# A change to a kernel

A Trainium2 kernel in raw Bass. Each change is traced through the code before it is run; then its result is given, and at the end why.

## The inputs

From the reference program:

~~~python
kernel_name = 'mk_gnn_ffn_d1_gnn_r8_321a0a'
~~~

The reference program's inputs, by name, type and shape:

~~~text
x: float32 [6250, 512]
src: int32 [106250]
dst: int32 [106250]
L0_gnn_W_self: float32 [512, 512]
L0_gnn_b_self: float32 [512]
L0_gnn_W_neigh: float32 [512, 512]
L0_gnn_gamma: float32 [512]
L0_gnn_beta: float32 [512]
L0_gnn_alpha: float32 []
L0_ffn_gate_weight: float32 [16, 512]
L0_ffn_w1: float32 [16, 256, 512]
L0_ffn_w2: float32 [16, 512, 256]
~~~

## The kernel

This version passes the check below. Parts that the changes do not touch are left out, as marked.

~~~python
import concourse.bass as bass
from concourse import mybir
from contextlib import ExitStack
P = 128
N, D, EXPERTS, FF = 6250, 512, 16, 256
EDGES = 106250
CHUNKS = D // P
TILES = -(-N // P)
TAIL = N - (TILES - 1) * P
HALF = 4
PARTS = -(-TILES // HALF)
UNROLL = 2 * HALF
ROUNDS = (TILES - 1) // UNROLL
GT = 4
GE_EDGES = GT * P
GROUPS = -(-EDGES // GE_EDGES)
GROUP_CHUNKS = -(-GROUPS // P)
STEPS = GROUPS + TILES
GRING = 4
BODY = 4
STEP_ROUNDS = STEPS // BODY
STEP_REST = STEPS - BODY * STEP_ROUNDS
HOTS = BODY
BANKS = 2
ZBITS = 18
LIST_AT = (2, 5, 10, 14)
HELD = 8
LIST_TILES = 16
SELF_AT = (17, 19, 21, 23, 25)
SLOTS = -(-2 * N // P) + EXPERTS
RING = 6
CAP = (TILES + 1) * P
DUMMY = EXPERTS * CAP
SCALE = 1024.0
TOP = 2.0 ** 13
EPS = 1e-5
CREDIT = UNROLL
STAGES = 4
assert STEP_REST == 1 and TILES == HALF * (PARTS - 1) + 1 and BODY == HALF
assert TILES == UNROLL * ROUNDS + 1 and SLOTS % RING == 0 and BODY * PARTS <= STEPS
def ready(i):
    return CREDIT + i + 1
def reuse(i, ring):
    return CREDIT - ring + i + 1
def masks(q, n):
    return HALF * q + n
class Count:
    def __init__(self, eng, sem, start):
        self.eng, self.sem, self.start, self.n = eng, sem, start, 0
    def link(self, ins):
        ins.then_inc(self.sem, 1)
        self.n += 1
        self.eng.wait_ge(self.sem, self.start + self.n)
def part_tiles(q):
    return range(HALF * q, min(HALF * (q + 1), TILES))
def rows_of(i):
    return TAIL if i == TILES - 1 else P
def build(nc, x, src, dst, w_self, b_self, w_neigh, gamma, beta, alpha, gate_t, w1_t, w2_t, out):
    f32, f16, bf16, i32 = mybir.dt.float32, mybir.dt.float16, mybir.dt.bfloat16, mybir.dt.int32
    ALU = mybir.AluOpType
    ACT = mybir.ActivationFunctionType
    X = mybir.AxisListType.X
    ds = bass.ds
    ctx = ExitStack()
    with ctx:
        def sem(name):
            return ctx.enter_context(nc.semaphore(name))
        def sems(name, n):
            return [sem(f"{name}{i}") for i in range(n)]
        def sb(name, shape, dt=f32):
            return ctx.enter_context(nc.sbuf_tensor(name, shape, dt))
        table = nc.dram_tensor("table", [N, 2 * D], f16).ap()
        x1_d = nc.dram_tensor("x1_d", [TILES * P, D], f32).ap()
        bucket = nc.dram_tensor("bucket", [DUMMY + P + 16 * GRING, 2 * D], f16).ap()
        slots = sb("slots", [P, TILES, D])
        slots16 = slots[:, :, :].bitcast(f16)
        xt = slots16.rearrange("p t (a c n) -> p t a c n", a=2, c=CHUNKS)
        wparts = sb("wparts", [P, 2, 2, CHUNKS, D], f16)
        wsp, wnp = wparts[:, 0, :, :, :], wparts[:, 1, :, :, :]
        gwp = sb("gwp", [P, 2, CHUNKS, EXPERTS], f16)
        gammab = sb("gammab", [P, D])
        betab = sb("betab", [P, D])
        alphab = sb("alphab", [P, 1])
        alpha_less = sb("alpha_less", [P, 1])
        ident = sb("ident", [P, P])
        identh = sb("identh", [P, P], f16)
        identb = sb("identb", [P, P], bf16)
        ones = sb("ones", [P, P])
        before = sb("before", [P, EXPERTS + 1])
        before16 = sb("before16", [P, P], bf16)
        ones16 = sb("ones16", [P, P], bf16)
        onesh = sb("onesh", [P, 1], f16)
        kilo = sb("kilo", [P, P], f16)
        bparts = sb("bparts", [P, D], f16)
        shift = sb("shift", [EXPERTS, EXPERTS + 1])
        iota_row = sb("iota_row", [P, P])
# ... lines 97 to 109 left out
        fix = sb("fix", [P, UNROLL])
        gs = sb("gs", [P, UNROLL])
        gb = sb("gb", [P, UNROLL])
        norm1 = sb("norm1", [P, 8])
        wmax = sb("wmax", [P, 3 + EXPERTS])
        wpow = sb("wpow", [4, 16])
        wscale = sb("wscale", [P, 9])
        WORK = 18320
        work = sb("work", [P, WORK])
        place = [0]
        def cut(words, start=None):
            if start is not None:
                place[0] = start
            a = place[0]
            place[0] += words
            assert place[0] <= WORK, place[0]
            return work[:, a:a + words]
        xin = cut(UNROLL * D, 0).rearrange("p (b n) -> p b n", b=UNROLL)
        xs = cut(HALF * D).rearrange("p (b n) -> p b n", b=HALF)
        tb = cut(HALF * D).bitcast(f16).rearrange("p (b n) -> p b n", b=HALF)
        RAW_AT = place[0]
        wst = cut((2 * D + EXPERTS) * CHUNKS)
        ws, wn, gw = (wst[:, a * CHUNKS:b * CHUNKS].rearrange("p (c n) -> p c n", c=CHUNKS)
                      for a, b in ((0, D), (D, 2 * D), (2 * D, 2 * D + EXPERTS)))
        bself = cut(D)
        TABLES = GROUPS * GT + (STEPS + 3) * GT + 2 * STEPS + GROUP_CHUNKS * P + TILES
        assert place[0] <= WORK - TABLES
        idx_all = cut(GROUPS * GT, WORK - TABLES).bitcast(i32)
        negd = cut((STEPS + 3) * GT)
        tilerow = cut(STEPS).bitcast(i32)
        grouprow = cut(STEPS).bitcast(i32)
        finrow = cut(GROUP_CHUNKS * P).bitcast(i32)
        turnrow = cut(TILES).bitcast(i32)
        mixw = sb("mixw", [P, 2, TILES, EXPERTS])
        scratch = slots[:, TILES - LIST_TILES:TILES, :].rearrange("p t n -> p (t n)")
        b_at = [0]
        def cut_b(words):
            b_at[0] += words
            return scratch[:, b_at[0] - words:b_at[0]]
# ... lines 149 to 161 left out
        fin = cut_b(GROUP_CHUNKS)
        bhi = cut_b(D // 2).bitcast(f16)
        blo = cut_b(D // 2).bitcast(f16)
        bsel = cut_b(2)
        assert b_at[0] <= LIST_TILES * D
        gath = cut(GRING * GT * D, 0).bitcast(f16).rearrange("p (g w n) -> p g w n", g=GRING, w=GT)
        gath_row = gath.rearrange("p g w n -> p (g w n)")
        hot = cut(HOTS * GT * P // 2).bitcast(f16).rearrange("p (h w n) -> p h w n", h=HOTS, w=GT)
        away = cut(2 * GT * P // 2).bitcast(f16).rearrange("p (h w n) -> p h w n", h=2, w=GT)
        xl = cut(2 * D).rearrange("p (b n) -> p b n", b=2)
        hb, ub, x2f = cut(D), cut(D), cut(D)
        stage = cut(CHUNKS * FF).rearrange("p (c n) -> p c n", c=CHUNKS)
        assert place[0] <= WORK - TABLES
        D_AT = CHUNKS * EXPERTS * FF
        x2t = cut(2 * D, D_AT).bitcast(f16).rearrange("p (b a c n) -> p b a c n", b=2, a=2, c=CHUNKS)
        GE = HALF * EXPERTS
        def small():
            return cut(GE).rearrange("p (b e) -> p b e", b=HALF)
# ... lines 180 to 184 left out
        run = cut((HALF + 1) * EXPERTS // 2).bitcast(bf16).rearrange("p (b e) -> p b e", b=HALF + 1)
        w1 = cut(CHUNKS * EXPERTS * FF, 0).bitcast(f16).rearrange("p (e c a n) -> p e c a n", e=EXPERTS, c=CHUNKS, a=2)
        hid = cut(RING * FF).rearrange("p (b n) -> p b n", b=RING)
        old = wparts[:, :, :, :, :].rearrange("p w a c n -> p (w a c n)")
        stage2 = old.bitcast(f32)[:, 0:STAGES * CHUNKS * FF].rearrange("p (b c n) -> p b c n", b=STAGES, c=CHUNKS)
        xft = old[:, 0:RING * 2 * D].rearrange("p (b a c n) -> p b a c n", b=RING, a=2, c=CHUNKS)
        sums = slots[:, TILES - HELD:TILES, :].rearrange("p t (h f) -> p (t h) f", f=FF)
        rowk = betab[0:1, 0:SLOTS].bitcast(i32)
# ... lines 193 to 201 left out
        ystack, ylow = cut(D // 2).bitcast(bf16), cut(D)
        STACKED = TILES * 8 * EXPERTS
        stack = old[:, 0:STACKED].bitcast(bf16).rearrange("p (t n) -> p t n", t=TILES)
        after = old[:, STACKED:STACKED + 4 * 448].bitcast(f32)
        diag = after[:, 0:512].rearrange("p (c e f) -> p c e f", c=2, e=EXPERTS)
        same = after[:, 512:768].rearrange("p (e f) -> p e f", e=EXPERTS)
        rep = after[0:EXPERTS, 768:896]
        zero = sb("zero", [P, D])
        y16 = mixw[0:EXPERTS, 1, :, :].rearrange("p t e -> p (t e)")[:, 0:D]
        ps = ctx.enter_context(nc.psum_tensor("ps", [P, 8, 512], f32))
        HBANK = 0
        def bank16(b, dt=f16):
            return ps[:, b, :].bitcast(dt)
        s_const, s_edge, s_pad = sem("s_const"), sem("s_edge"), sem("s_pad")
        s_wn, s_w = sem("s_wn"), sem("s_w")
        a_x, a_st = sems("a_x", UNROLL), sems("a_st", HALF)
        a_stat, a_xs, a_t, a_hi, a_lo, a_mm, a_zhi, a_z = [sem(f"a_{n}") for n in ("stat", "xs", "t", "hi", "lo", "mm", "zhi", "z")]
        b_cmp, b_cnt, b_later, b_jb, b_hit, b_fin, b_idx, b_rel, b_row, b_done = [
            sem(f"b_{n}") for n in ("cmp", "cnt", "later", "jb", "hit", "fin", "idx", "rel", "row", "done")]
        w_max, w_tr, w_diag, w_bc, w_scale, w_hi, w_lo = [sem(f"w_{n}") for n in
                                                          ("max", "tr", "diag", "bc", "scale", "hi", "lo")]
        v_max, v_hi, v_lo = [sem(f"v_{n}") for n in ("max", "hi", "lo")]
        v_ld, v_ld2 = sem("v_ld"), sems("v_ld2", STAGES)
        c_g = sems("c_g", GRING)
        c_step, c_away, c_hot, c_ev, c_mm, c_self = [sem(f"c_{n}") for n in ("step", "away", "hot", "ev", "mm", "self")]
        d_x, d_st = sems("d_res", 2), sems("d_st", 2)
        d_x1, d_x2, d_t2, d_xt = [sem(f"d_{n}") for n in ("x1", "x2", "t2", "xt")]
        d_lg, d_mask, d_pos, d_row = [sem(f"d_{n}") for n in ("lg", "mask", "pos", "row")]
        d_sc = [[sems(f"d_sc{par}{k}", HALF) for k in range(2)] for par in range(2)]
        e_cnt, e_n, e_base, e_reach, e_list, e_done, e_fill = [sem(f"e_{n}") for n in
                                                               ("cnt", "n", "base", "reach", "list", "done", "fill")]
        f_x = sems("f_x", RING)
        f_zero, f_mm, f_hid, f_acc = [sem(f"f_{n}") for n in
                                        ("zero", "mm", "hid", "acc")]
        g_w2 = sems("g_w2", 4)
        g_sum, g_diag, g_y, g_ys, g_rep, g_yst = [sem(f"g_{n}") for n in
                                                               ("sum", "diag", "y", "ys", "rep", "yst")]
        g_ex, g_exd, g_soft, g_mixw, g_rt, g_rts, g_o, g_x, g_out = [sem(f"g_{n}") for n in
                                                                     ("ex", "exd", "soft", "mixw", "rt", "rts", "o", "x", "out")]
        f_back = sem("f_back")
        v_link, r_link, k_link, p_link, q_link = sem("v_link"), sem("r_link"), sem("k_link"), sem("p_link"), sem("q_link")
        def rounds(eng, body):
            with eng.Fori(0, ROUNDS) as it:
                body(it, UNROLL, P)
            body(ROUNDS, 1, TAIL)
        LAST = PARTS - 1
        def scattered(eng):
            for par in range(2):
                for k in range(2):
                    for b in range(HALF):
                        eng.wait_ge(d_sc[par][k][b], 16 * (1 + len(range(HALF * par + b, TILES, UNROLL))))
        def steps(eng, body):
            for it in range(PARTS - 1):
                body(it, BODY, BODY)
            body(PARTS - 1, BODY, 1, rows=TAIL)
            with eng.Fori(PARTS, STEP_ROUNDS) as it:
                body(it, BODY, 0)
            body(STEP_ROUNDS, STEP_REST, 0)
        def chunks16(a, rows):
            return a.rearrange("p (a c n) -> p a c n", a=2, c=CHUNKS)[:, :, :, 0:rows]
        block = ctx.enter_context(nc.Block())
        @block.sync
        def _(sp):
# ... lines 265 to 274 left out
            for a, t in ((src, srci), (dst, dsti)):
                for lo, hi in ((0, half), (half, whole)):
                    sp.dma_start(t[lo:hi, GROUP_CHUNKS - 1, :],
                                 a[early + lo * GE_EDGES:early + hi * GE_EDGES].rearrange("(p e) -> p e", e=GE_EDGES)).then_inc(s_edge, 16)
                sp.dma_start(t[whole:whole + 1, GROUP_CHUNKS - 1, 0:rest],
                             a[early + whole * GE_EDGES:EDGES].rearrange("(p e) -> p e", p=1)).then_inc(s_edge, 16)
            def load_x(i):
                r = rows_of(i)
                if i >= UNROLL:
                    sp.wait_ge(a_xs, i - UNROLL + 1)
                sp.dma_start(xin[0:r, i % UNROLL, :], x[i * P:i * P + r, :]).then_inc(a_x[i % UNROLL], 16)
            def store_table(i):
                r = rows_of(i)
                sp.wait_ge(a_z, i + 1)
                sp.dma_start(table[i * P:i * P + r, :], tb[0:r, i % HALF, :]).then_inc(a_st[i % HALF], 16)
            for i in range(UNROLL):
                load_x(i)
            for i in range(TILES + 2):
                if i + UNROLL < TILES:
                    load_x(i + UNROLL)
                if i >= 2:
                    store_table(i - 2)
            def load_res(it, b, rows=P):
                sp.wait_ge(d_st[b % 2], 16 * (2 * it + b // 2 + 1))
                sp.nop(nofuse=True)
                sp.wait_ge(d_x2, HALF * it + b + 1)
                sp.dma_start(xl[0:rows, b % 2, :], x[ds((HALF * it + b) * P, rows), :]).then_inc(d_x[b % 2], 16)
            def load_w1(it, b):
                j = HALF * it + b
                sp.wait_ge(v_max, j + 1)
                sp.dma_start(stage[:, :, :].rearrange("p c n -> p (c n)"), w1_t[ds(j * P, P), :]).then_inc(v_ld, 16)
            def store_x1(it, b, rows=P):
                sp.wait_ge(d_x1, HALF * it + b + 1)
                sp.dma_start(x1_d[ds((HALF * it + b) * P, rows), :], xl[0:rows, b % 2, :]).then_inc(d_st[b % 2], 16)
            def gnn(it, maxima, then_tail=False):
                for b in range(HALF):
                    if b + 1 < HALF:
                        load_res(it, b + 1)
                    else:
                        load_res(it + 1, 0, TAIL if then_tail else P)
                    if maxima:
                        load_w1(it, b)
                    store_x1(it, b)
            sp.wait_ge(w_lo, 2)
            for b in range(HALF):
                sp.wait_ge(a_st[b], 16 * len(range(b, TILES, HALF)))
            load_res(0, 0)
            with sp.Fori(0, EXPERTS // HALF) as it:
# ... lines 323 to 336 left out
            sp.wait_ge(e_n, 1)
            zeros = zero[:, :].bitcast(f16)
            for e in range(EXPERTS):
                at = sp.value_load(fillrow[0:1, e:e + 1], min_val=e * CAP, max_val=e * CAP + N)
# ... lines 341 to 354 left out
            def store_out(it, n, rows):
                for b in range(n):
                    i = UNROLL * it + b
                    sp.wait_ge(g_x, ready(i))
                    sp.dma_start(out[ds(i * P, rows), :], slots[0:rows, ds(i, 1), :]).then_inc(g_out, 16)
# ... lines 360 to 362 left out
        def _(pool):
# ... lines 364 to 394 left out
            for n, s in enumerate(c_g):
                pool.dma_start(bucket[DUMMY + P + 16 * n:DUMMY + P + 16 * (n + 1), :],
                               zero[16 * n:16 * (n + 1), :].bitcast(f16)).then_inc(s, 16 * GT)
            for b in range(HALF):
                pool.wait_ge(a_st[b], 16 * len(range(b, TILES, HALF)))
            pool.wait_ge(b_done, 1)
            for s in c_g:
                pool.wait_ge(s, 16 * GT)
# ... lines 403 to 413 left out
            for n, done in enumerate(d_sc[0][0] + d_sc[0][1] + d_sc[1][0] + d_sc[1][1]):
                pool.dma_start(bucket[DUMMY + n * share:DUMMY + (n + 1) * share, :],
                               zero[n * share:(n + 1) * share, :].bitcast(f16)).then_inc(done, 16)
            for q in range(PARTS):
                pool.wait_ge(d_row, q + 1)
                pool.nop(nofuse=True)
                for i in part_tiles(q):
                    r, b = rows_of(i), i % HALF
                    for k, done in enumerate(d_sc[q % 2]):
                        pool.indirect_dma_start(
# ... lines 424 to 435 left out
        @block.scalar
        def _(act):
            act.sem_inc(g_rts, CREDIT)
            act.sem_inc(c_self, 2)
            act.sem_inc(f_hid, RING)
            act.dma_start(wn[:, :, :], w_neigh.rearrange("(c p) n -> p c n", p=P)).then_inc(s_wn, 16)
            for to, what in ((ws[:, :, :], w_self.rearrange("(c p) n -> p c n", p=P)),
                             (gw[:, :, :], gate_t.rearrange("(c p) n -> p c n", p=P)),
                             (bself[:, :], b_self.to_broadcast([P, D])), (alphab[:, :], alpha.to_broadcast([P, 1])),
                             (gammab[:, :], gamma.to_broadcast([P, D])), (betab[:, :], beta.to_broadcast([P, D]))):
                act.dma_start(to, what).then_inc(s_w, 16)
            def normal(i):
                r, b = rows_of(i), i % UNROLL
                act.wait_ge(a_stat, i // HALF + 1)
                if i >= HALF:
                    act.wait_ge(a_t, i - HALF + 1)
                act.activation(xs[0:r, i % HALF, :], xin[0:r, b, :], ACT.Identity, bias=gb[0:r, b:b + 1],
                               scale=gs[0:r, b:b + 1]).then_inc(a_xs, 1)
            def turned_high(i):
                r = rows_of(i)
                act.wait_ge(a_t, i + 1)
                if i >= HALF:
                    act.wait_ge(a_mm, i - HALF + 1)
                act.copy(xt[:, i, 0, :, 0:r], ps[:, i % 2, :].rearrange("p (c n) -> p c n", c=CHUNKS)[:, :, 0:r]
                         ).then_inc(a_hi, 1)
            def neigh_high(i):
                r = rows_of(i)
                act.wait_ge(a_mm, i + 1)
                if i >= HALF:
                    act.wait_ge(a_st[i % HALF], 16 * (i // HALF))
                act.activation(tb[0:r, i % HALF, 0:D], ps[0:r, 2 + i % 2, :], ACT.Copy, scale=2.0 ** -ZBITS).then_inc(a_zhi, 1)
            act.wait_ge(w_scale, 1)
            act.activation(wnp[:, 0, :, :], wn[:, :, :], ACT.Copy, scale=wscale[:, 0:1]).then_inc(w_hi, 1)
            normal(0)
            normal(1)
            for i in range(TILES):
                if i == TILES - LIST_TILES:
                    act.wait_ge(b_done, 1)
                turned_high(i)
                if i + 2 < TILES:
                    normal(i + 2)
                if i:
                    neigh_high(i - 1)
                if i == SELF_AT[2]:
                    act.wait_ge(w_scale, 2)
                    act.activation(wsp[:, 0, :, :], ws[:, :, :], ACT.Copy, scale=wscale[:, 1:2])
                    act.activation(gwp[:, 0, :, :], gw[:, :, :], ACT.Copy, scale=wscale[:, 2:3]).then_inc(w_hi, 1)
            neigh_high(TILES - 1)
            act.wait_ge(s_const, 2)
            act.wait_ge(b_done, 1)
            for b in range(HALF):
                act.wait_ge(a_st[b], 16 * len(range(b, TILES, HALF)))
            def distance(k, par):
                for w in range(GT):
                    last = act.activation(away[:, par, w, :], iota_row[:, :], ACT.Abs, bias=negd[:, ds(GT * k + w, 1)])
                last.then_inc(c_away, 1)
            def one_hots(k, slot):
                act.wait_ge(c_away, k + 1)
                act.wait_ge(c_step, k + 1)
                act.activation(hot[:, slot, :, :], away[:, slot % 2, :, :], ACT.Relu, bias=ones[:, 0:1],
                               scale=-1.0).then_inc(c_hot, 1)
            def take_self(i, b, rows):
                act.wait_ge(c_mm, i + 1)
                act.nop(nofuse=True)
                act.activation(slots[0:rows, ds(i, 1), :], ps[0:rows, 5 + b, :].unsqueeze(1), ACT.Copy,
                               scale=wscale[0:rows, 5:6]).then_inc(c_self, 1)
            def body(it, n, sides, rows=P):
                for s in range(n):
                    k = BODY * it + s
                    act.wait_ge(c_hot, k + 2)
                    distance(k + 3, (s + 3) % 2)
                    one_hots(k + 2, (s + 2) % HOTS)
                    if s < sides:
                        take_self(k, s % 2, rows)
# ... lines 510 to 517 left out
            def w1_high(e):
                act.wait_ge(v_ld2[e % STAGES], 16 * (e // STAGES + 1))
                act.activation(w1[:, e, :, 0, :], stage2[:, e % STAGES, :, :], ACT.Copy, scale=wscale[:, 3:4]).then_inc(v_hi, 1)
            for q in range(PARTS):
                for n, i in enumerate(part_tiles(q)):
                    r, b = rows_of(i), i % 2
                    act.wait_ge(d_t2, i + 1)
                    if i >= 2:
                        act.wait_ge(d_lg, i - 1)
                    act.copy(x2t[:, b, :, :, 0:r], chunks16(bank16(4 + b), r)).then_inc(d_xt, 1)
                    if n % 2 and 2 * q + n // 2 < EXPERTS:
                        w1_high(2 * q + n // 2)
            act.wait_ge(g_ex, 1)
            act.activation(top[:, 1, :], top[:, 1, :], ACT.Exp, scale=wscale[:, 6:7]).then_inc(g_exd, 1)
            act.wait_ge(e_cnt, 1)
            scattered(act)
            for b in range(2):
                act.wait_ge(d_st[b], 16 * (1 + len(range(b, TILES, 2))))
            def load_x1(i, rows):
                act.dma_start(slots[0:rows, ds(i, 1), :], x1_d[ds(i * P, rows), :].unsqueeze(1)).then_inc(f_back, 16)
            def hidden(it, loads):
                for b in range(RING):
                    k = RING * it + b
                    act.wait_ge(f_mm, RING + k + 1)
                    act.wait_ge(f_acc, k + 1)
                    act.activation(hid[:, b, :], ps[:, HBANK + b, 0:FF], ACT.Silu, scale=wscale[:, 7:8]).then_inc(f_hid, 1)
                    if loads:
                        load_x1(k, P)
# ... lines 546 to 556 left out
            def mix(it, n, rows):
                for b in range(n):
                    i = UNROLL * it + b
                    act.wait_ge(g_rt, ready(i))
                    act.wait_ge(g_o, reuse(i, 2))
                    act.copy(mixt[:, b % 2, 0:rows], ps[:, 1 + b % 2, 0:rows]).then_inc(g_rts, 1)
            rounds(act, mix)
        @block.tensor
        def _(pe):
# ... lines 566 to 569 left out
            def powers(n, cols, bank, turns):
                pe.wait_ge(w_max, turns)
                pe.transpose(ps[0:n, bank, 0:P], cols, ident[:, :]).then_inc(w_tr, 1)
                pe.wait_ge(w_diag, turns)
                pe.matmul(ps[:, bank, 256:256 + 2 * n], ones[0:n, :], wpow[0:n, 4:4 + 2 * n], start=True, stop=True).then_inc(w_bc, 1)
            def split_mm(to, left, right, n, start=True):
                last = None
                for c in range(n):
                    for a, w in ((0, 0), (0, 1), (1, 0)):
                        last = pe.matmul(to, left(a, c), right(w, c), start=start and c == 0 and a == 0 and w == 0,
                                         stop=c == n - 1 and a == 1)
                return last
            NJ = TILES - 1
            def count_passed():
                pe.wait_ge(b_cmp, 1)
                for c in range(GROUP_CHUNKS):
                    last = pe.matmul(ps[0:NJ, 6, 0:1], passed[:, c, :], ones[:, 0:1], start=c == 0,
                                     stop=c == GROUP_CHUNKS - 1)
                last.then_inc(b_cnt, 1)
                for c in range(GROUP_CHUNKS):
                    for w in range(GT):
                        last = pe.transpose(ps[:, 4 + c, w * P:(w + 1) * P], srcf[:, c, w * P:(w + 1) * P], ident[:, :])
                last.then_inc(b_idx, 1)
            def tiles_of_steps():
                pe.wait_ge(b_later, 1)
                pe.matmul(ps[:, 7, 0:STEPS], ones[0:NJ, :], later[0:NJ, :], start=True, stop=True).then_inc(b_jb, 1)
            def edges_of_steps(lo, hi):
                pe.wait_ge(b_hit, 1)
                for w in range(lo, hi):
                    for c in range(GROUP_CHUNKS):
                        last = pe.matmul(ps[:, 4 + w, 0:STEPS], dstf[:, c, w * P:(w + 1) * P], hit[:, c, :],
                                         start=c == 0, stop=c == GROUP_CHUNKS - 1)
                last.then_inc(b_rel, 1)
            def ends():
                pe.wait_ge(b_fin, 1)
                for c in range(GROUP_CHUNKS):
                    pe.matmul(ps[0:1, 4, c * P:(c + 1) * P], fin[:, c:c + 1], ident[:, :], start=True, stop=True)
                pe.matmul(ps[0:1, 4, 256:256 + NJ], turnat[0:NJ, :], ident[0:NJ, 0:NJ], start=True, stop=True).then_inc(b_row, 1)
            lists = {LIST_AT[0]: count_passed, LIST_AT[1]: tiles_of_steps, LIST_AT[2]: lambda: edges_of_steps(0, 2),
                     LIST_AT[2] + 1: lambda: edges_of_steps(2, 4), LIST_AT[3]: ends,
                     SELF_AT[1]: lambda: powers(2, wmax[:, 1:3], 7, 2)}
            def turn_x(i):
                r = rows_of(i)
                pe.wait_ge(a_xs, i + 1)
                if i >= 2:
                    pe.wait_ge(a_lo, i - 1)
                for c in range(CHUNKS):
                    last = pe.transpose(ps[:, i % 2, c * P:c * P + r], xs[0:r, i % HALF, c * P:(c + 1) * P], ident[0:r, 0:r])
                last.then_inc(a_t, 1)
            def project(i):
                r = rows_of(i)
                pe.wait_ge(a_lo, i + 1)
                if i >= 2:
                    pe.wait_ge(a_z, i - 1)
                split_mm(ps[0:r, 2 + i % 2, :], lambda a, c: xt[:, i, a, c, 0:r], lambda w, c: wnp[:, w, c, :],
                         CHUNKS).then_inc(a_mm, 1)
            pe.wait_ge(s_const, 1)
            powers(1, wmax[:, 0:1], 7, 1)
            turn_x(0)
            pe.wait_ge(w_lo, 1)
            for i in range(TILES):
                if i + 1 < TILES:
                    turn_x(i + 1)
                project(i)
                if i in lists:
                    lists[i]()
            pe.wait_ge(b_done, 1)
            pe.wait_ge(w_lo, 2)
            pe.wait_ge(a_z, TILES)
            pe.wait_ge(s_const, 2)
            zero16 = zero[:, :].bitcast(f16)
            for b in range(BANKS):
                pe.matmul(ps[:, b, :], zero16[:, 0:P], zero16[:, 0:D], start=True, stop=True, skip_group_check=True)
                pe.matmul(ps[:, BANKS + b, 0:1], zero16[:, 0:P], zero16[:, 0:1], start=True, stop=True, skip_group_check=True)
            def step(it, s):
                k = BODY * it + s
                tile = pe.value_load(tilerow[0:1, ds(k, 1)], min_val=1, max_val=TILES)
                group = pe.value_load(grouprow[0:1, ds(k, 1)], min_val=16 * 2 * GRING, max_val=16 * (GROUPS - 1 + 2 * GRING))
# ... lines 648 to 660 left out
            def side(it, s, rows):
                i = BODY * it + s
                pe.wait_ge(c_self, i + 1)
                to = ps[0:rows, 5 + s % 2, :]
                pe.matmul(to, kilo[:, 0:rows], bparts[:, :], start=True, stop=False)
                split_mm(to, lambda a, c: xt[:, i, a, c, 0:rows], lambda w, c: wsp[:, w, c, :], CHUNKS,
                         start=False).then_inc(c_mm, 1)
            def body(it, n, sides, rows=P):
                for s in range(n):
                    step(it, s)
                    if s < sides:
                        side(it, s, rows)
            steps(pe, body)
            powers(1, wmax[:, 2:3], 7, 3)
            def turn_x2(i):
                r, b = rows_of(i), i % 2
                pe.wait_ge(d_x2, 2 + i + 1)
                if i >= 2:
                    pe.wait_ge(d_xt, i - 1)
                for k in range(2 * CHUNKS):
                    last = pe.transpose(bank16(4 + b)[:, k * P:k * P + r], slots16[0:r, i, k * P:(k + 1) * P], identh[0:r, 0:r])
                last.then_inc(d_t2, 1)
            def gate(i):
                r, b = rows_of(i), i % 2
                pe.wait_ge(d_xt, i + 1)
                at = i % HALF * EXPERTS
                split_mm(ps[0:r, 6 - 3 * (i // HALF % 2), at:at + EXPERTS], lambda a, c: x2t[:, b, a, c, 0:r], lambda w, c: gwp[:, w, c, :],
                         CHUNKS).then_inc(d_lg, 1)
            def place(q):
                n, r = len(part_tiles(q)), rows_of(part_tiles(q)[-1])
                pe.wait_ge(d_mask, masks(q, n))
                pe.matmul(ps[0:r, 7, 0:n * EXPERTS], before16[0:r, 0:r], mask[0:r, 0:n, :].rearrange("p b e -> p (b e)"),
                          start=True, stop=False)
                pe.matmul(ps[0:r, 7, 0:n * EXPERTS], ones16[:, 0:r], run[:, 0:n, :].rearrange("p b e -> p (b e)"),
                          start=False, stop=True).then_inc(d_pos, 1)
# ... lines 696 to 715 left out
            def hidden(it, b):
                k = RING * it + b
                e = pe.value_load(expk[0:1, ds(k, 1)], min_val=0, max_val=EXPERTS - 1)
                pe.wait_ge(f_x[b], 16 * (it + 1))
                pe.wait_ge(f_hid, k + 1)
                split_mm(ps[:, HBANK + b, 0:FF].unsqueeze(1), lambda a, c: xft[:, b, a, c, :], lambda w, c: w1[:, ds(e, 1), c, w, :],
                         CHUNKS).then_inc(f_mm, 1)
            with pe.Fori(0, SLOTS // RING) as it:
                for b in range(RING):
# ... lines 725 to 743 left out
                def turn_weights(b):
                    i = UNROLL * it + b
                    pe.wait_ge(g_rts, reuse(i, 2))
                    pe.matmul(ps[:, 1 + b % 2, 0:rows].unsqueeze(1), stack[0:rows, ds(i, 1), :], identb[0:rows, 0:rows],
                              start=True, stop=True).then_inc(g_rt, 1)
                def combine(b):
                    i = UNROLL * it + b
                    pe.wait_ge(g_rts, ready(i))
                    pe.wait_ge(g_x, reuse(i, 2))
                    pe.matmul(ps[0:rows, 3 + b % 2, :], mixt[:, b % 2, 0:rows], ystack[:, :],
                              start=True, stop=True).then_inc(g_o, 1)
# ... lines 755 to 761 left out
        def _(dve):
# ... lines 763 to 768 left out
            NJ = TILES - 1
            flat = lambda a: a.rearrange("p c n -> p (c n)")
            MAGIC = 0x5f3759df
            def rstd_chain(ln, cols):
                v, g, f = var[:, 0:cols], guess[:, 0:cols], fix[:, 0:cols]
                ln.link(dve.tensor_scalar(f.bitcast(i32), v.bitcast(i32), 1, None, ALU.logical_shift_right))
                ln.link(dve.tensor_scalar(g.bitcast(i32), f.bitcast(i32), -1.0, float(MAGIC), ALU.mult, ALU.add))
                for _ in range(3):
                    ln.link(dve.tensor_tensor(f, g, g, ALU.mult))
                    ln.link(dve.scalar_tensor_tensor(f, f, -0.5, v, ALU.mult, ALU.mult))
                    ln.link(dve.scalar_tensor_tensor(g, f, 1.5, g, ALU.add, ALU.mult))
            def powers(n, bank, to, turns):
                dve.wait_ge(w_tr, turns)
                w = wpow[0:n, :]
                ln.link(dve.tensor_reduce(w[:, 0:1], ps[0:n, bank, 0:P], X, ALU.max))
                ln.link(dve.tensor_scalar(w[:, 0:1], w[:, 0:1], 1e-30, None, ALU.max))
                ln.link(dve.tensor_scalar(w[:, 1:2].bitcast(i32), w[:, 0:1].bitcast(i32), 0x7f800000, None, ALU.bitwise_and))
                ln.link(dve.reciprocal(w[:, 2:3], w[:, 1:2]))
                ln.link(dve.tensor_scalar(w[:, 2:3], w[:, 2:3], TOP, None, ALU.mult))
                ln.link(dve.tensor_scalar(w[:, 1:2], w[:, 1:2], 1.0 / (TOP * SCALE), None, ALU.mult))
                dve.tensor_scalar(w[:, 4:4 + n], ident[0:n, 0:n], w[:, 2:3], None, ALU.mult)
                dve.tensor_scalar(w[:, 4 + n:4 + 2 * n], ident[0:n, 0:n], w[:, 1:2], None, ALU.mult).then_inc(w_diag, 1)
                dve.wait_ge(w_bc, turns)
                dve.tensor_copy(wscale[:, to:to + n], ps[:, bank, 256:256 + n])
                dve.tensor_copy(wscale[:, 4 + to:4 + to + n], ps[:, bank, 256 + n:256 + 2 * n]).then_inc(w_scale, 1)
            def passed_tiles():
                dve.wait_ge(s_edge, 16 * 8)
                dve.tensor_copy(srcf[:, :, :], srci[:, :, :])
                ln.link(dve.tensor_copy(dstf[:, :, :], dsti[:, :, :]))
                ln.link(dve.tensor_reduce(most[:, :], dstf[:, :, :], X, ALU.max))
                LASTC = slice(GROUP_CHUNKS - 1, GROUP_CHUNKS)
                ln.link(dve.tensor_scalar(turnat[:, :], iota_p[:, LASTC], float(GROUPS), 1e6, ALU.is_ge, ALU.mult))
                ln.link(dve.tensor_tensor(most[:, LASTC], most[:, LASTC], turnat[:, :], ALU.add))
                dve.tensor_tensor(passed[:, :, :], bounds[:, :].unsqueeze(1).to_broadcast([P, GROUP_CHUNKS, NJ]),
                                  most[:, :].unsqueeze(2).to_broadcast([P, GROUP_CHUNKS, NJ]), ALU.is_gt).then_inc(b_cmp, 1)
            def turns():
                dve.wait_ge(b_cnt, 1)
                ln.link(dve.tensor_tensor(turnat[0:NJ, :], ps[0:NJ, 6, 0:1], iota_p[0:NJ, 0:1], ALU.add))
                dve.tensor_scalar(later[0:NJ, :], kvals[0:NJ, :], turnat[0:NJ, :], None, ALU.is_gt).then_inc(b_later, 1)
                dve.wait_ge(b_idx, 1)
                for c in range(GROUP_CHUNKS):
                    n = min(P, GROUPS - c * P)
                    dve.tensor_copy(idx_all[:, c * GE_EDGES:c * GE_EDGES + n * GT].rearrange("p (g w) -> p w g", w=GT),
                                    ps[:, 4 + c, :].rearrange("p (w g) -> p w g", w=GT)[:, :, 0:n])
            def hits():
                dve.wait_ge(b_jb, 1)
                ln.link(dve.tensor_copy(jall[:, :], ps[:, 7, 0:STEPS]))
                ln.link(dve.tensor_tensor(tall[:, :], kvals[:, :], jall[:, :], ALU.subtract))
                for c in range(GROUP_CHUNKS):
                    last = dve.tensor_scalar(hit[:, c, :], tall[:, :], iota_p[:, c:c + 1], None, ALU.is_equal)
                last.then_inc(b_hit, 1)
                for c in range(GROUP_CHUNKS):
                    last = dve.tensor_scalar(upto[:, c, :], tall[:, :], iota_p[:, c:c + 1], None, ALU.is_le)
                ln.link(last)
                ln.link(dve.tensor_reduce(fin[:, :], upto[:, :, :], X, ALU.add))
            def step_rows():
                dve.tensor_scalar(tilerow[0:1, :], jall[0:1, :], 1.0, None, ALU.add)
                ln.link(dve.tensor_scalar(clip[0:1, :], tall[0:1, :], float(GROUPS - 1), float(2 * GRING), ALU.min, ALU.add))
                dve.tensor_scalar(grouprow[0:1, :], clip[0:1, :], 16.0, None, ALU.mult)
            def distances():
                dve.memset(negd[:, STEPS * GT:(STEPS + 3) * GT], 0.0)
                dve.wait_ge(b_rel, 2)
                dve.scalar_tensor_tensor(negd[:, 0:STEPS * GT].rearrange("p (k w) -> p w k", w=GT),
                                         jall[:, :].unsqueeze(1).to_broadcast([P, GT, STEPS]), float(P),
                                         ps[:, 4:4 + GT, 0:STEPS], ALU.mult, ALU.subtract).then_inc(b_fin, 1)
            def end_rows():
                dve.wait_ge(b_row, 1)
                dve.tensor_scalar(finrow[0:1, :], ps[0:1, 4, 0:GROUP_CHUNKS * P], float(HOTS), None, ALU.add)
                dve.tensor_scalar(turnrow[0:1, 0:NJ], ps[0:1, 4, 256:256 + NJ], float(HOTS + 1), None, ALU.add).then_inc(b_done, 1)
            lists = {LIST_AT[0] - 1: passed_tiles, LIST_AT[1] - 1: turns, LIST_AT[2] - 2: hits, LIST_AT[2] - 1: step_rows,
                     LIST_AT[3] - 1: distances, LIST_AT[3] + 1: end_rows}
            def stats_of(i):
                r = rows_of(i)
                dve.wait_ge(a_x[i % UNROLL], 16 * (i // UNROLL + 1))
                return dve.bn_stats(stats[0:r, i % HALF, :], xin[0:r, i % UNROLL, :])
            def scales_of(q):
                tiles = part_tiles(q)
                n, r, c0 = len(tiles), slice(0, rows_of(tiles[-1])), q % 2 * HALF
                for m in range(n):
                    last = dve.bn_aggr(mv[r, m, :], stats[r, m, :])
                ln.link(last)
                ln.link(dve.tensor_scalar(var[:, 0:HALF], mv[:, 0:HALF, 1], EPS, None, ALU.add))
                rstd_chain(ln, HALF)
                at = slice(q * HALF, q * HALF + n)
                dve.tensor_scalar(rstd1[r, at], guess[r, 0:n], 1.0, None, ALU.add)
                ln.link(dve.scalar_tensor_tensor(nmr[r, at], mv[r, 0:n, 0], -1.0, guess[r, 0:n], ALU.mult, ALU.mult))
                if q >= 2:
                    dve.wait_ge(a_xs, HALF * (q - 1))
                dve.tensor_scalar(gs[r, c0:c0 + n], guess[r, 0:n], SCALE, None, ALU.mult)
                dve.tensor_scalar(gb[r, c0:c0 + n], nmr[r, at], SCALE, None, ALU.mult).then_inc(a_stat, 1)
            def turned_low(i):
                r = rows_of(i)
                dve.wait_ge(a_hi, i + 1)
                dve.tensor_tensor(xt[:, i, 1, :, 0:r], ps[:, i % 2, :].rearrange("p (c n) -> p c n", c=CHUNKS)[:, :, 0:r],
                                  xt[:, i, 0, :, 0:r], ALU.subtract).then_inc(a_lo, 1)
            def neigh_low(i):
                r = rows_of(i)
                dve.wait_ge(a_zhi, i + 1)
                dve.scalar_tensor_tensor(tb[0:r, i % HALF, D:2 * D], ps[0:r, 2 + i % 2, :], 2.0 ** -ZBITS, tb[0:r, i % HALF, 0:D],
                                         ALU.mult, ALU.subtract).then_inc(a_z, 1)
            def self_maxima():
                dve.wait_ge(s_w, 16 * 6)
                dve.tensor_reduce(wmax[:, 1:2], flat(ws[:, :, :]), X, ALU.max, apply_absolute_value=True)
                dve.tensor_reduce(wmax[:, 2:3], flat(gw[:, :, :]), X, ALU.max, apply_absolute_value=True)
                ln.link(dve.tensor_reduce(wmax[:, 3:4], bself[:, :], X, ALU.max, apply_absolute_value=True))
                dve.tensor_tensor(wmax[:, 1:2], wmax[:, 1:2], wmax[:, 3:4], ALU.max).then_inc(w_max, 1)
            def self_bias():
                dve.wait_ge(w_scale, 2)
                dve.tensor_scalar(alpha_less[:, :], alphab[:, :], 1.0, None, ALU.subtract)
                ln.link(dve.tensor_scalar(bhi[:, :], bself[:, :], wscale[:, 1:2], None, ALU.mult))
                dve.tensor_scalar(bsel[:, 0:1], iota_p[:, 0:1], 0.0, None, ALU.is_equal)
                dve.tensor_scalar(bsel[:, 1:2], iota_p[:, 0:1], 1.0, None, ALU.is_equal)
                ln.link(dve.scalar_tensor_tensor(blo[:, :], bself[:, :], wscale[:, 1:2], bhi[:, :], ALU.mult, ALU.subtract))
                ln.link(dve.tensor_scalar(blo[:, :], blo[:, :], bsel[:, 1:2], None, ALU.mult))
                dve.scalar_tensor_tensor(bparts[:, :], bhi[:, :], bsel[:, 0:1], blo[:, :], ALU.mult, ALU.add)
            def self_low():
                dve.wait_ge(w_hi, 2)
                dve.scalar_tensor_tensor(wsp[:, 1, :, :], ws[:, :, :], wscale[:, 1:2], wsp[:, 0, :, :], ALU.mult, ALU.subtract)
                dve.scalar_tensor_tensor(gwp[:, 1, :, :], gw[:, :, :], wscale[:, 2:3], gwp[:, 0, :, :],
                                         ALU.mult, ALU.subtract).then_inc(w_lo, 1)
            lists.update({SELF_AT[0]: self_maxima, SELF_AT[1]: lambda: powers(2, 7, 1, 2), SELF_AT[2]: self_bias,
                          SELF_AT[4]: self_low})
            dve.wait_ge(s_const, 1)
            dve.wait_ge(s_wn, 16)
            dve.tensor_reduce(wmax[:, 0:1], flat(wn[:, :, :]), X, ALU.max, apply_absolute_value=True).then_inc(w_max, 1)
            powers(1, 7, 0, 1)
            dve.wait_ge(w_scale, 1)
            dve.tensor_scalar(wscale[:, 8:9], wscale[:, 4:5], 2.0 ** ZBITS, None, ALU.mult)
            for i in part_tiles(0):
                last = stats_of(i)
            ln.link(last)
            dve.nop(nofuse=True)
            scales_of(0)
            dve.wait_ge(w_hi, 1)
            dve.scalar_tensor_tensor(wnp[:, 1, :, :], wn[:, :, :], wscale[:, 0:1], wnp[:, 0, :, :],
                                     ALU.mult, ALU.subtract).then_inc(w_lo, 1)
            for i in range(TILES):
                turned_low(i)
                if i:
                    neigh_low(i - 1)
                for j in (HALF + 2 * i, HALF + 2 * i + 1) if i < HALF // 2 else ():
                    last = stats_of(j)
                    if j == UNROLL - 1:
                        ln.link(last)
                        dve.nop(nofuse=True)
                        scales_of(1)
                for j in (UNROLL + 2 * (i - HALF // 2), UNROLL + 2 * (i - HALF // 2) + 1) if HALF // 2 <= i < HALF else \
                        (i + UNROLL,) if i >= HALF and i + UNROLL < TILES else ():
                    q = j // HALF
                    last = stats_of(j)
                    if j == part_tiles(q)[-1]:
                        ln.link(last)
                        dve.nop(nofuse=True)
# ... lines 922 to 926 left out
            LINKS = 38
            def gnn(it, b, rows=P, maxima=False, tail=False):
# ... lines 929 to 946 left out
                def moments(of):
                    ln.link(dve.bn_stats(stats[r, 0, :], of))
                    dve.nop(nofuse=True)
                    ln.link(dve.bn_aggr(norm1[r, 0:2], stats[r, 0, :]))
                    ln.link(dve.tensor_scalar(var[r, 0:1], norm1[r, 1:2], EPS, None, ALU.add))
                    rstd_chain(ln, 1)
                moments(slot)
                ln.link(dve.scalar_tensor_tensor(hb[r, :].unsqueeze(1), slot, mean, gammab[r, :].unsqueeze(1), ALU.subtract, ALU.mult))
                ln.link(dve.scalar_tensor_tensor(hb[r, :], hb[r, :], guess[r, 0:1], betab[r, :], ALU.mult, ALU.add))
                ln.link(dve.tensor_scalar(ub[r, :], hb[r, :], 0.0, alpha_less[r, :], ALU.min, ALU.mult))
# ... lines 957 to 965 left out
                ln.link(dve.tensor_scalar(hi, x1.unsqueeze(1), mean, unit, ALU.subtract, ALU.mult))
                dve.tensor_tensor(lo, x2f[r, :].unsqueeze(1), hi, ALU.subtract).then_inc(d_x2, 1)
                if maxima:
                    dve.wait_ge(v_ld, 16 * (j + 1))
                    dve.tensor_reduce(wmax[:, ds(j + 3, 1)], flat(stage[:, :, :]), X, ALU.max,
                                      apply_absolute_value=True).then_inc(v_max, 1)
                assert ln.n == LINKS, ln.n
            dve.wait_ge(b_done, 1)
            with dve.Fori(0, EXPERTS // HALF) as it:
                for b in range(HALF):
# ... lines 976 to 985 left out
            def w1_low(e):
                dve.wait_ge(v_hi, e + 1)
                dve.scalar_tensor_tensor(w1[:, e, :, 1, :], stage2[:, e % STAGES, :, :], wscale[:, 3:4], w1[:, e, :, 0, :],
                                         ALU.mult, ALU.subtract).then_inc(v_lo, 1)
            def route(q):
                tiles = part_tiles(q)
# ... lines 992 to 1039 left out
            dve.tensor_reduce(es[0:EXPERTS, 1:2], steps49[:, :], X, ALU.add).then_inc(e_n, 1)
            dve.tensor_tensor(top[:, 1, :], top[:, 1, :], top[:, 0, :], ALU.subtract).then_inc(g_ex, 1)
            ln.link(dve.tensor_scalar(es[0:EXPERTS, 4:5], es[0:EXPERTS, 0:1], 1.0, None, ALU.max))
            dve.reciprocal(es[0:EXPERTS, 5:6], es[0:EXPERTS, 4:5])
# ... lines 1044 to 1064 left out
            def gather(it, b):
                k = RING * it + b
                e = dve.value_load(expk[0:1, ds(k, 1)], min_val=0, max_val=EXPERTS - 1)
                dve.wait_ge(f_acc, RING + k)
                dve.wait_ge(f_hid, RING + k + 1)
                dve.tensor_tensor(sums[:, ds(e, 1), :], sums[:, ds(e, 1), :], hid[:, b:b + 1, :], ALU.add).then_inc(f_acc, 1)
# ... lines 1071 to 1114 left out
            def mix(it, n, rows):
                for b in range(n):
                    i = UNROLL * it + b
                    slot = slots[0:rows, ds(i, 1), :]
                    dve.wait_ge(g_o, ready(i))
                    dve.tensor_tensor(slot, slot, ps[0:rows, 3 + b % 2, :].unsqueeze(1), ALU.add).then_inc(g_x, 1)
            rounds(dve, mix)
def kernel(x, src, dst, L0_gnn_W_self, L0_gnn_b_self, L0_gnn_W_neigh, L0_gnn_gamma, L0_gnn_beta, L0_gnn_alpha,
# ... lines 1123 to 1137 left out
    args = [nc.dram_tensor(n, a.shape, mybir.dt.from_np(a.dtype), kind="ExternalInput").ap() for n, a in arrays.items()]
    args.append(nc.dram_tensor("out_x", (N, D), mybir.dt.float32, kind="ExternalOutput").ap())
# ... lines 1140 to 1143 left out
~~~

## The check

Each version is built for the chip and then run in the instruction-level simulator with its race detector on. The run must end, and the outputs must be finite and agree with the reference within bounds. A version can fail by a data race, a semaphore race, a deadlock, NaN or inf, wrong values, a read of memory that it has not written, or a refusal by the build. The simulator fills memory that was never written with NaN and refuses most reads of bytes that still belong to an earlier tile. The race detector takes semaphore waits and drains, with what follows from them, as order. Queue order serves between TensorE's matmuls and transposes, except in the row-tile case below; on another engine it does not order a compute instruction's write after an earlier compute instruction's read, whatever the distance. It also counts as data races, when nothing orders them, two engines on one PSUM bank and 32-partition quadrant, reads included; two matmuls from different row tiles of one tiling mode into one bank and quadrant; and two Pool instructions in which different Q7 cores both read or both write the same 16 partitions, the cores being counted from each operand's start partition. A wait on an engine's compute instruction covers its earlier compute instructions. Most reads of SBUF or PSUM bytes last written under another tensor's name are refused, padding included.

## Change 1, to the kernel above

~~~diff
--- before.py
+++ after.py
@@ -126,6 +126,7 @@
             return work[:, a:a + words]
         xin = cut(UNROLL * D, 0).rearrange("p (b n) -> p b n", b=UNROLL)
         xs = cut(HALF * D).rearrange("p (b n) -> p b n", b=HALF)
+        xp = cut(HALF * D).bitcast(f16).rearrange("p (b n) -> p b n", b=HALF)
         tb = cut(HALF * D).bitcast(f16).rearrange("p (b n) -> p b n", b=HALF)
         RAW_AT = place[0]
         wst = cut((2 * D + EXPERTS) * CHUNKS)
@@ -214,8 +215,8 @@
             return ps[:, b, :].bitcast(dt)
         s_const, s_edge, s_pad = sem("s_const"), sem("s_edge"), sem("s_pad")
         s_wn, s_w = sem("s_wn"), sem("s_w")
-        a_x, a_st = sems("a_x", UNROLL), sems("a_st", HALF)
-        a_stat, a_xs, a_t, a_hi, a_lo, a_mm, a_zhi, a_z = [sem(f"a_{n}") for n in ("stat", "xs", "t", "hi", "lo", "mm", "zhi", "z")]
+        a_x, a_st, a_turn = sems("a_x", UNROLL), sems("a_st", HALF), sems("a_turn", HALF)
+        a_stat, a_xs, a_lo, a_mm, a_zhi, a_z = [sem(f"a_{n}") for n in ("stat", "xs", "lo", "mm", "zhi", "z")]
         b_cmp, b_cnt, b_later, b_jb, b_hit, b_fin, b_idx, b_rel, b_row, b_done = [
             sem(f"b_{n}") for n in ("cmp", "cnt", "later", "jb", "hit", "fin", "idx", "rel", "row", "done")]
         w_max, w_tr, w_diag, w_bc, w_scale, w_hi, w_lo = [sem(f"w_{n}") for n in
@@ -287,13 +288,21 @@
                 r = rows_of(i)
                 sp.wait_ge(a_z, i + 1)
                 sp.dma_start(table[i * P:i * P + r, :], tb[0:r, i % HALF, :]).then_inc(a_st[i % HALF], 16)
+            def turn_x(i):
+                if i == TILES - LIST_TILES:
+                    sp.wait_ge(b_done, 1)
+                sp.wait_ge(a_lo, i + 1)
+                sp.dma_start_transpose(xt[:, i, :, :, :].rearrange("p a c n -> p (a c) n"), xp[:, i % HALF, :]
+                                       ).then_inc(a_turn[i % HALF], 16)
             for i in range(UNROLL):
                 load_x(i)
-            for i in range(TILES + 2):
+            for i in range(TILES + 3):
+                if i < TILES:
+                    turn_x(i)
                 if i + UNROLL < TILES:
                     load_x(i + UNROLL)
-                if i >= 2:
-                    store_table(i - 2)
+                if i >= 3:
+                    store_table(i - 3)
             def load_res(it, b, rows=P):
                 sp.wait_ge(d_st[b % 2], 16 * (2 * it + b // 2 + 1))
                 sp.nop(nofuse=True)
@@ -448,16 +457,11 @@
                 r, b = rows_of(i), i % UNROLL
                 act.wait_ge(a_stat, i // HALF + 1)
                 if i >= HALF:
-                    act.wait_ge(a_t, i - HALF + 1)
-                act.activation(xs[0:r, i % HALF, :], xin[0:r, b, :], ACT.Identity, bias=gb[0:r, b:b + 1],
+                    act.wait_ge(a_lo, i - HALF + 1)
+                    act.wait_ge(a_turn[i % HALF], 16 * (i // HALF))
+                act.activation(xs[0:r, i % HALF, :], xin[0:r, b, :], ACT.Identity, bias=gb[0:r, b:b + 1], scale=gs[0:r, b:b + 1])
+                act.activation(xp[0:r, i % HALF, 0:D], xin[0:r, b, :], ACT.Identity, bias=gb[0:r, b:b + 1],
                                scale=gs[0:r, b:b + 1]).then_inc(a_xs, 1)
-            def turned_high(i):
-                r = rows_of(i)
-                act.wait_ge(a_t, i + 1)
-                if i >= HALF:
-                    act.wait_ge(a_mm, i - HALF + 1)
-                act.copy(xt[:, i, 0, :, 0:r], ps[:, i % 2, :].rearrange("p (c n) -> p c n", c=CHUNKS)[:, :, 0:r]
-                         ).then_inc(a_hi, 1)
             def neigh_high(i):
                 r = rows_of(i)
                 act.wait_ge(a_mm, i + 1)
@@ -466,14 +470,11 @@
                 act.activation(tb[0:r, i % HALF, 0:D], ps[0:r, 2 + i % 2, :], ACT.Copy, scale=2.0 ** -ZBITS).then_inc(a_zhi, 1)
             act.wait_ge(w_scale, 1)
             act.activation(wnp[:, 0, :, :], wn[:, :, :], ACT.Copy, scale=wscale[:, 0:1]).then_inc(w_hi, 1)
-            normal(0)
-            normal(1)
+            for i in range(HALF - 1):
+                normal(i)
             for i in range(TILES):
-                if i == TILES - LIST_TILES:
-                    act.wait_ge(b_done, 1)
-                turned_high(i)
-                if i + 2 < TILES:
-                    normal(i + 2)
+                if i + HALF - 1 < TILES:
+                    normal(i + HALF - 1)
                 if i:
                     neigh_high(i - 1)
                 if i == SELF_AT[2]:
@@ -608,28 +609,17 @@
             lists = {LIST_AT[0]: count_passed, LIST_AT[1]: tiles_of_steps, LIST_AT[2]: lambda: edges_of_steps(0, 2),
                      LIST_AT[2] + 1: lambda: edges_of_steps(2, 4), LIST_AT[3]: ends,
                      SELF_AT[1]: lambda: powers(2, wmax[:, 1:3], 7, 2)}
-            def turn_x(i):
-                r = rows_of(i)
-                pe.wait_ge(a_xs, i + 1)
-                if i >= 2:
-                    pe.wait_ge(a_lo, i - 1)
-                for c in range(CHUNKS):
-                    last = pe.transpose(ps[:, i % 2, c * P:c * P + r], xs[0:r, i % HALF, c * P:(c + 1) * P], ident[0:r, 0:r])
-                last.then_inc(a_t, 1)
             def project(i):
                 r = rows_of(i)
-                pe.wait_ge(a_lo, i + 1)
+                pe.wait_ge(a_turn[i % HALF], 16 * (i // HALF + 1))
                 if i >= 2:
                     pe.wait_ge(a_z, i - 1)
                 split_mm(ps[0:r, 2 + i % 2, :], lambda a, c: xt[:, i, a, c, 0:r], lambda w, c: wnp[:, w, c, :],
                          CHUNKS).then_inc(a_mm, 1)
             pe.wait_ge(s_const, 1)
             powers(1, wmax[:, 0:1], 7, 1)
-            turn_x(0)
             pe.wait_ge(w_lo, 1)
             for i in range(TILES):
-                if i + 1 < TILES:
-                    turn_x(i + 1)
                 project(i)
                 if i in lists:
                     lists[i]()
@@ -856,11 +846,10 @@
                     dve.wait_ge(a_xs, HALF * (q - 1))
                 dve.tensor_scalar(gs[r, c0:c0 + n], guess[r, 0:n], SCALE, None, ALU.mult)
                 dve.tensor_scalar(gb[r, c0:c0 + n], nmr[r, at], SCALE, None, ALU.mult).then_inc(a_stat, 1)
-            def turned_low(i):
-                r = rows_of(i)
-                dve.wait_ge(a_hi, i + 1)
-                dve.tensor_tensor(xt[:, i, 1, :, 0:r], ps[:, i % 2, :].rearrange("p (c n) -> p c n", c=CHUNKS)[:, :, 0:r],
-                                  xt[:, i, 0, :, 0:r], ALU.subtract).then_inc(a_lo, 1)
+            def parted_low(i):
+                r, b = rows_of(i), i % HALF
+                dve.wait_ge(a_xs, i + 1)
+                dve.tensor_tensor(xp[0:r, b, D:2 * D], xs[0:r, b, :], xp[0:r, b, 0:D], ALU.subtract).then_inc(a_lo, 1)
             def neigh_low(i):
                 r = rows_of(i)
                 dve.wait_ge(a_zhi, i + 1)
@@ -888,6 +877,8 @@
                                          ALU.mult, ALU.subtract).then_inc(w_lo, 1)
             lists.update({SELF_AT[0]: self_maxima, SELF_AT[1]: lambda: powers(2, 7, 1, 2), SELF_AT[2]: self_bias,
                           SELF_AT[4]: self_low})
+            for b in range(HALF):
+                dve.memset(xp[:, b, :], 0.0)
             dve.wait_ge(s_const, 1)
             dve.wait_ge(s_wn, 16)
             dve.tensor_reduce(wmax[:, 0:1], flat(wn[:, :, :]), X, ALU.max, apply_absolute_value=True).then_inc(w_max, 1)
@@ -902,8 +893,10 @@
             dve.wait_ge(w_hi, 1)
             dve.scalar_tensor_tensor(wnp[:, 1, :, :], wn[:, :, :], wscale[:, 0:1], wnp[:, 0, :, :],
                                      ALU.mult, ALU.subtract).then_inc(w_lo, 1)
+            parted_low(0)
             for i in range(TILES):
-                turned_low(i)
+                if i + 1 < TILES:
+                    parted_low(i + 1)
                 if i:
                     neigh_low(i - 1)
                 for j in (HALF + 2 * i, HALF + 2 * i + 1) if i < HALF // 2 else ():
~~~

### Trace

1. The hunks, in order.
 - `xp`: a new f16 cut of HALF*D words in `work`. `tb`, `RAW_AT`, `wst` and `bself` move up by 2048 words.
 - Semaphores: `a_t` and `a_hi` go, and four `a_turn` come.
 - SP: `turn_x(i)` is a DMA transpose from `xp` slot i%4 to `xt` tile i. `store_table` lags by three instead of two.
 - ACT `normal`: two activations, into `xs` and `xp`, with new waits. `turned_high` goes.
 - ACT loop: three `normal` calls first, then `normal(i + HALF - 1)` inside the loop.
 - PE: `turn_x` goes (banks 0 and 1). `project` waits on `a_turn`.
 - DVE: `parted_low` replaces `turned_low`.
 - DVE: `xp` is set to zero at the start.
 - DVE loop: `parted_low(0)` before it, `parted_low(i + 1)` inside.

2. Space. In words per partition, `xin` 4096, `xs` 2048, `xp` 2048 and `tb` 2048 end at 10240; `wst` is 1040*4 = 4160, ending at 14400; `bself` 512, ending at 14912. GROUPS = 208, STEPS = 257, so TABLES = 832 + 1040 + 514 + 256 + 49 = 2691, and WORK - TABLES = 15629. `assert place[0] <= WORK - TABLES` holds, with 717 words (2868 bytes) to spare. Other uses of `RAW_AT`, if any, are in left-out lines.

3. Does the moved `tb` (8192..10240) meet a later overlay unordered? `gath` ends at 8192; `hot` is 8192..9216, `away` reaches 9728 and `xl` 10752. ACT writes `hot` and `away` only after `act.wait_ge(a_st[b], ...)` for all tiles, and SP loads `xl` after the same waits plus `w_lo` 2. `gath` now covers `xp`; Pool waits for every `a_st`, which follows `a_z`, `a_zhi`, `a_mm` and so `a_turn`. Closed by those waits.

4. Is the transpose legal and does it give the right layout? The source is f16 [128, 1024], the destination SBUF [128, 8, 128], from SP. The Trainium skill's DMA page asks for HWDGE, an SBUF destination, a 2-byte dtype and a partition count that is a multiple of 16, and mentions SBUF-to-SBUF transfers through the crossbar. Column a*512 + c*128 + p goes to block 4a + c, partition p, which is what `xt[:, i, a, c, 0:r]` expects if each 128-column block is transposed. No printed line shows another transposing DMA; nothing more can be settled there.

5. Who writes `xp` before the transpose reads all 128 partitions? `dve.memset(xp[:, b, :], 0.0)` covers all four slots. ACT's first write follows `a_stat`, incremented by DVE later than the memsets. On the last tile r = 106, so rows 106..127 of slot 0 still hold tile 44: finite, and project reads only `0:r` columns. Closed.

6. Reuse of slots. `normal(4)` overwrites `xs` and `xp` slot 0 after `a_lo` ≥ 1 (DVE has read `xs` 0) and `a_turn[0]` ≥ 16 (the transpose of tile 0 has read `xp`). `parted_low(4)` writes the low half after `a_xs` 5, hence also after that transpose. One transpose per semaphore is in flight, since the next one on the slot needs `a_lo` 5, which needs the previous 16. Closed.

7. The lists in `slots` tiles 33..48. SP waits `b_done` before `turn_x(33)`. `self_bias`, at DVE trip 21, uses `bhi` and `blo` there after `b_done`; `turn_x(33)` also waits `a_lo` 34, from `parted_low(33)` in DVE trip 32, which covers trip 21. Closed.

8. SP order. Trip i issues `turn_x(i)` (`a_lo` i+1), `load_x(i+8)` (`a_xs` i+1) and `store_table(i-3)` (`a_z` i-2). The first eight loads are issued before the loop, so stats 0..7 need nothing from it. No cycle arises from SP alone.

9. ACT's earlier issue of `normal`, against DVE's order: does ACT ask for statistics before DVE can give them? ACT: `normal(0)`, `normal(1)`, `normal(2)` need `a_stat` ≥ 1, which `scales_of(0)` gives before the DVE loop. ACT trip 0: `normal(3)`, 3//4 + 1 = 1, passes once its `a_stat` is 1; there is no `neigh_high`, since i = 0.
 ACT trip 1: `if i + HALF - 1 < TILES: normal(i + HALF - 1)` is `normal(4)`, whose first wait is `act.wait_ge(a_stat, i // HALF + 1)`, now ≥ 2. Only after it comes `neigh_high(0)`, which alone makes `a_zhi` 1.

10. DVE on the same trips. Before the loop: `scales_of(0)`, `parted_low(0)`. Trip 0: `parted_low(1)`, then j = 4, 5, stats only. Trip 1: `parted_low(2)` (needs `a_xs` 3, given by `normal(2)`), then `if i: neigh_low(i - 1)`, which is `dve.wait_ge(a_zhi, i + 1)` with value 1. Only after that come j = HALF + 2*1 = 6 and 7, and at j == UNROLL - 1 = 7 `scales_of(1)`, whose last instruction raises `a_stat` to 2.

11. So ACT holds at `a_stat` ≥ 2 in front of `neigh_high(0)`, and DVE holds at `a_zhi` ≥ 1 in front of `scales_of(1)`. Could another writer break it? `a_stat` is incremented by `scales_of` alone and `a_zhi` by `neigh_high` alone in the printed lines. An unseen starting credit would undo the meaning of `wait_ge(a_stat, 1)` for tile 0, so none is plausible. Each engine issues in program order, so neither passes its wait.
 In the kernel before the change, ACT trip 1 made `normal(3)`, which needs only `a_stat` 1, then `neigh_high(0)`; `normal(4)` came in trip 2, by when DVE could finish trip 1. Advancing by one tile closes the loop.

12. What the others do then: PE completes `project(0)` and `project(1)`; `project(2)` waits `a_z` ≥ 1, which never comes. SP finishes `turn_x(2)`, then waits in `turn_x(3)` for `a_lo` 4, DVE's trip 2. Nothing outside the two engines can release them.

13. Weighing. Space, slot reuse, the stale tail rows and the overlays all close. The remaining open matter is the builder's acceptance of an SBUF-source transpose, which the DMA rules support. The cycle of steps 9 to 11 is met on every schedule, in the second trip, before any table row can be stored. The forecast is that the run stops there, with ACT waiting for `a_stat` 2 and DVE for `a_zhi` 1.

Verdict before the run: it deadlocks (chance of passing: 3 in 100).

### Result

The version deadlocked.

~~~text
DeadlockException: Deadlock detected!
simulate(): machine quiescent with 43 timeline(s) still parked — deadlock:
  core 0 I-1219: parked on SemWait { wait: SyncWait { sync_type: semaphore, id: 113, ant_name: Some("a_st0"), wait_mode: sem_ge_imm, wait_value: Some(208), wait_reg: None }, receive_overhead_ns: 8 }
  core 0 I-17867: parked on SemWait { wait: SyncWait { sync_type: semaphore, id: 125, ant_name: Some("a_zhi"), wait_mode: sem_ge_imm, wait_value: Some(1), wait_reg: None }, receive_overhead_ns: 7 }
  core 0 I-6349: parked on SemWait { wait: SyncWait { sync_type: semaphore, id: 121, ant_name: Some("a_stat"), wait_mode: sem_ge_imm, wait_value: Some(2), wait_reg: None }, receive_overhead_ns: 4 }
  core 0 I-7959: parked on SemWait { wait: SyncWait { sync_type: semaphore, id: 126, ant_name: Some("a_z"), wait_mode: sem_ge_imm, wait_value: Some(1), wait_reg: None }, receive_overhead_ns: 29 }
[cut]
~~~

## Trying a fix

Steps 9 to 11 found this fault. `a_stat` 2 is the scalar engine's wait in `normal(4)`, `a_zhi` 1 the vector engine's in `neigh_low(0)`; step 12 gives `a_z` 1 to `project(2)`. `a_st0` 208 needs the stores. `neigh_high` must precede `normal` in each trip.

~~~diff
--- before.py
+++ after.py
@@ -474,8 +474,8 @@
                 normal(i)
             for i in range(TILES):
+                if i:
+                    neigh_high(i - 1)
                 if i + HALF - 1 < TILES:
                     normal(i + HALF - 1)
-                if i:
-                    neigh_high(i - 1)
                 if i == SELF_AT[2]:
                     act.wait_ge(w_scale, 2)
~~~

In trip 1 `neigh_high(0)` now needs only `project(0)`, so `neigh_low(0)` and `scales_of(1)` follow and `normal(4)` gets `a_stat` 2. Later parts q are scaled in vector trip 4q - 5, ahead of `normal(4q)` in trip 4q - 3. No count or space changes. The remaining risk is what the deadlock hid: the transpose's block layout, ordering over the overlays, and left-out lines that use `RAW_AT`. Chance of passing: 85 in 100.

The patched version passed the check.

The pass confirms that the swap cures the cycle; it was not run on a chip. `neigh_high` "must precede `normal` in each trip" is too strong: of the ACT trips, 1 alone needs it. "vector trip 4q - 5" fails for q = 12, whose single tile 48 comes in trip 40. Trip i still holds `normal(i + HALF - 1)`, but from trip 1 on each `normal` in the loop waits behind `neigh_high`. ACT's order of `normal` and `neigh_high` calls is thereby again that of the kernel before the change; the DMA transpose stays. The forecast names left-out uses of `RAW_AT` as a risk.

## Why change 1 failed

Each engine takes its stream in order, so a signal placed behind a wait cannot release that wait. The rule comes from the code's order and waits. Before the change, a two-tile lead kept the next part's first tile one trip later. A chip would be expected to hang too: the Trainium skill's page on hangs names an unsatisfiable set of semaphore waits as a cause (not run).

The trace in hindsight. The forecast of a deadlock was right; steps 9 to 11 decided it and hold. Step 12 places SP: "then waits in `turn_x(3)` for `a_lo` 4"; `parted_low(3)` is in DVE's trip 2, so this agrees with the code, though the message lines shown do not include it. Step 4 left the transpose's layout open, and step 13 the builder's acceptance: the first run showed that it builds, and the pass of the patched version, which keeps the transpose, supports the layout, for the simulator only. Step 2 left open whether left-out lines use `RAW_AT`; the pass shows no harm from them.

To carry over. When a change makes one engine run further ahead in a software pipeline, write out the first trips of both engines and check that no wait for the next batch's signal stands in front of the instruction that the other engine needs to produce that signal.
